# A change to a kernel

A Trainium2 kernel in raw Bass. Each change is traced through the code before it is run; then its result is given, and at the end why.

## The inputs

The reference program's inputs, by name, type and shape:

~~~text
x: float32 [64, 128, 128]
ctx_1024: float32 [64, 77, 128]
fside_BxSxS2_0: float32 [64, 128, 77]
mask_BxSxS2_ik1: int32 [64, 128, 77]
g_xattn: float32 [1]
g_ffn: float32 [1]
L0_xattn_wq_k: float32 [128, 128]
L0_xattn_wq_b: float32 [128]
L0_xattn_wk_k: float32 [128, 128]
L0_xattn_wk_b: float32 [128]
L0_xattn_wv_k: float32 [128, 128]
L0_xattn_wv_b: float32 [128]
L0_xattn_wo_k: float32 [128, 128]
L0_xattn_wo_b: float32 [128]
L0_ffn_expert_sel: float32 [32, 128]
L0_ffn_keys: float32 [32, 128, 64]
L0_ffn_values: float32 [32, 64, 128]
~~~

## The kernel

This version passes the check below. Parts that the changes do not touch are left out, as marked.

~~~python
from contextlib import ExitStack
import numpy as np
import concourse.bass as bass
from concourse import mybir
F32 = mybir.dt.float32
F16 = mybir.dt.float16
BF16 = mybir.dt.bfloat16
I32 = mybir.dt.int32
U16 = mybir.dt.uint16
ALU = mybir.AluOpType
ACT = mybir.ActivationFunctionType
AX = mybir.AxisListType
ABSMAX = bass.bass_isa.ReduceOp.absmax
P = 128
B, S, D = 64, 128, 128
KEYS = 77
H, DH = 16, 8
QUADS = 4
KMAIN = 64
KREM = KEYS - KMAIN
HALF = H // 2
EXPERTS, FE, TOP = 32, 64, 4
BLOCKS = EXPERTS * FE // P
TILES = 4
GROUPS = B // TILES
GT = TILES * P
UNROLL = 4
LAG = 4
NEAR = 6
FAR_CUT = 2
X_CUTS = [0, 8, 16, 40, 64]
EARLY = 40
MID = 7
FIRST = 24
MAIN_STEP = P + 2 * DH
CTX_COLS = 2 * P
REM_STEP = P + HALF * DH
EPS = 1e-5
HIDDEN_SHIFT = 2.0 ** -5
SCALED_EXP = 12
LEAST_EXP = 20
EXP_MASK = 0x7F800000
CHUNKS = [("rem", 0), ("main", 0), ("main", 1), ("main", 2),
          ("main", 3), ("rem", 1), ("main", 4), ("main", 5),
          ("main", 6), ("main", 7)]
SETS = [CHUNKS[0:4], CHUNKS[4:8], CHUNKS[8:10]]
def build(nc, x, ctx_in, fside, mask, g_xattn, g_ffn, wq, bq, wk, bk, wv, bv, wo, bo,
          expert_sel, keys, values, ident_c, headmask_c, remmask_c, gatesel_c, restart_c, out, gates_dram):
    with ExitStack() as stack:
        def sb(name, shape, dt=F32):
            return stack.enter_context(nc.sbuf_tensor(name, shape, dt))
        def sem(name):
            return stack.enter_context(nc.semaphore(name))
        def sems(name, n):
            return [sem(f"{name}{i}") for i in range(n)]
        ps = stack.enter_context(nc.psum_tensor("ps", [P, 8, 512], F32))
        bank_ct, bank_proj, bank_lg, bank_pt, bank_o = 0, 1, (2, 3), (4, 5, 6), 7
        bank_sg, bank_xy, bank_u, bank_g, bank_y = 2, 1, (3, 0), (4, 5), (6, 7)
        ident = sb("ident", [P, P])
        identb = sb("identb", [P, P], BF16)
        headmask = sb("headmask", [P, 4])
        remmask = sb("remmask", [P, P])
        gates_all = sb("gates_all", [EXPERTS, GT])
        gates_far = sb("gates_far", [P, BLOCKS - NEAR, GT])
        gatesel = sb("gatesel", [96, EXPERTS, FE], U16)
        restart = sb("restart", [P, P])
        wq_sb, wk_sb, wv_sb, wo_sb = (sb(n, [P, P]) for n in ("wq_sb", "wk_sb", "wv_sb", "wo_sb"))
        wo_g = sb("wo_g", [P, P])
        bias_q, bias_k, bias_qs = sb("bias_q", [P, 1]), sb("bias_k", [P, 1]), sb("bias_qs", [P, 1])
        bv_rows, bo_rows = sb("bv_rows", [P, P]), sb("bo_rows", [P, P])
        bv_rem, bo_g = sb("bv_rem", [P, P]), sb("bo_g", [P, P])
        gates_in, gates_tanh = sb("gates_in", [P, 2]), sb("gates_tanh", [P, 2])
        keys_raw = sb("keys_raw", [P, EXPERTS * FE])
        values_raw = sb("values_raw", [P, BLOCKS * P])
        keys_hi, keys_lo = sb("keys_hi", [P, EXPERTS * FE], F16), sb("keys_lo", [P, EXPERTS * FE], F16)
        values_hi, values_lo = sb("values_hi", [P, BLOCKS * P], F16), sb("values_lo", [P, BLOCKS * P], F16)
        selT = sb("selT", [P, EXPERTS])
        sel_hi, sel_lo = sb("sel_hi", [P, EXPERTS], F16), sb("sel_lo", [P, EXPERTS], F16)
        magn, magn_all = sb("magn", [P, 3]), sb("magn_all", [P, 3])
        magn_exp = sb("magn_exp", [P, 3], I32)
        scaled = sb("scaled", [P, 2, P])
        scale_w, unscale_w = sb("scale_w", [P, 3]), sb("unscale_w", [P, 3])
        neg_unscale_sel, y_scale = sb("neg_unscale_sel", [P, 1]), sb("y_scale", [P, 2])
        x_all = sb("x_all", [P, B, D])
        bn1, bn2 = sb("bn1", [P, B, 6]), sb("bn2", [P, B, 6])
        mean1, mean2 = sb("mean1", [P, B]), sb("mean2", [P, B])
        rstd1, rstd2 = sb("rstd1", [P, B]), sb("rstd2", [P, B])
        norm_tmp = sb("norm_tmp", [P, 8, B])
        ctxT = sb("ctxT", [P, 2, CTX_COLS])
        prob_g = sb("prob_g", [P, 2, KEYS])
        mask_in = sb("mask_in", [P, 2, KEYS], I32)
        negm = sb("negm", [P, 2, KEYS])
        xn = sb("xn", [P, 2, D])
        ct = sb("ct", [P, 2, 2 * P])
        qT = sb("qT", [P, 2, P])
        kv = sb("kv", [P, 2, KEYS + 2 * P])
        kblk = sb("kblk", [P, 2, 4, KEYS])
        vmain = sb("vmain", [P, 2, HALF * MAIN_STEP])
        vrem_m, vrem = sb("vrem_m", [P, 2, P]), sb("vrem", [P, 2, 2 * REM_STEP])
        soft = sb("soft", [P, 2, H, KEYS])
        negmax, sums = sb("negmax", [P, 2, H]), sb("sums", [P, 2, H])
        rsum = sb("rsum", [P, 2, H])
        wmain, wrem = sb("wmain", [P, 2, H, KMAIN]), sb("wrem", [P, 2, 2, P])
        wT = sb("wT", [P, 2, len(CHUNKS), P])
        rexp = sb("rexp", [P, H, DH])
        oT = sb("oT", [P, P])
        xb = sb("xb", [P, 2, D])
        x2 = sb("x2", [P, TILES, D])
        x2_hi, x2_lo = sb("x2_hi", [P, 2, GT], F16), sb("x2_lo", [P, 2, GT], F16)
        egate, gate = sb("egate", [P, TILES, EXPERTS]), sb("gate", [P, TILES, EXPERTS])
        dgate = sb("dgate", [P, TILES, EXPERTS])
        best = sb("best", [P, TILES, 8])
        above, equal = sb("above", [P, TILES, EXPERTS]), sb("equal", [P, TILES, EXPERTS])
        n_above, rank = sb("n_above", [P, TILES]), sb("rank", [P, TILES, EXPERTS])
        rank2, taken = sb("rank2", [P, TILES, EXPERTS]), sb("taken", [P, TILES, EXPERTS])
        kept, gsel = sb("kept", [P, TILES, EXPERTS]), sb("gsel", [P, TILES, EXPERTS])
        grest1, grest2 = sb("grest1", [P, TILES, EXPERTS]), sb("grest2", [P, TILES, EXPERTS])
        gparts = sb("gparts", [P, TILES, 3, EXPERTS], BF16)
        gT = sb("gT", [96, 2, GT], BF16)
        relu_u = sb("relu_u", [P, 2, GT])
        hid = sb("hid", [P, LAG, GT])
        hid_hi, hid_lo = sb("hid_hi", [P, LAG, GT], F16), sb("hid_lo", [P, LAG, GT], F16)
        yT, y_out = sb("yT", [P, GT]), sb("y_out", [P, 2, TILES, D])
        weights_in, small_in = sem("weights_in"), sem("small_in")
        x_in = sems("x_in", len(X_CUTS) - 1)
        keys_in, values_in, late_in = sem("keys_in"), sem("values_in"), sem("late_in")
        zeroed, vzeroed, tanh_done, gated_w = sem("zeroed"), sem("vzeroed"), sem("tanh_done"), sem("gated_w")
        bn1_ready = sem("bn1_ready")
        ctx_ld, g_ld, mask_ld = sems("ctx_ld", 2), sems("g_ld", 2), sems("mask_ld", 2)
        negm_ready, xn_ready = sem("negm_ready"), sem("xn_ready")
        ct_done, ct_copied, proj_done = sem("ct_done"), sem("ct_copied"), sem("proj_done")
        q_ready, k_copied, v_copied = sem("q_ready"), sem("k_copied"), sem("v_copied")
        kblk_ready, vmain_ready = sem("kblk_ready"), sem("vmain_ready")
        vremm_ready, vrem_ready = sem("vremm_ready"), sem("vrem_ready")
        lg_done, lg_masked = sems("lg_done", QUADS), sems("lg_masked", QUADS)
        max_ready = sems("max_ready", 2)
        shifted, exp_done = sem("shifted"), sems("exp_done", 2)
        sumb_ready, rsum_ready = sem("sumb_ready"), sem("rsum_ready")
        w_ready = sems("w_ready", 2)
        pt_done, pt_copied = sems("pt_done", 3), sems("pt_copied", 3)
        rexp_ready, pv_done, oT_ready = sem("rexp_ready"), sem("pv_done"), sem("oT_ready")
        r_done, xb_ready, x1_ready = sem("r_done"), sem("xb_ready"), sem("x1_ready")
        bn2_ready = sem("bn2_ready")
        var_ready, root_done, rstd_ready = sems("var_ready", 5), sems("root_done", 5), sems("rstd_ready", 5)
        sel_split, scaled_ready, keys_split = sem("sel_split"), sem("scaled_ready"), sem("keys_split")
        magn_ready, magn_shared, exp_ready = sem("magn_ready"), sem("magn_shared"), sem("exp_ready")
        scale_ready, unscale_ready, yscale_ready = sem("scale_ready"), sem("unscale_ready"), sem("yscale_ready")
        x2_ready, xt_done, xhi_ready, xlo_ready = sem("x2_ready"), sem("xt_done"), sem("xhi_ready"), sem("xlo_ready")
        sel_done, egate_ready, gate_steps = sem("sel_done"), sem("egate_ready"), sem("gate_steps")
        gparts_ready, gt_done, gt_ready = sem("gparts_ready"), sem("gt_done"), sem("gt_ready")
        u_done, gb_done, relu_done, hid_ready = sem("u_done"), sem("gb_done"), sem("relu_done"), sem("hid_ready")
        hhi_ready, hlo_ready, down_done = sem("hhi_ready"), sem("hlo_ready"), sem("down_done")
        y_copied, yt_done, y_ready = sem("y_copied"), sem("yt_done"), sem("y_ready")
        stored = sems("stored", 2)
        gates_summed, gates_copied, gates_stored = sem("gates_summed"), sem("gates_copied"), sem("gates_stored")
        far_in = sems("far_in", (BLOCKS - NEAR) // FAR_CUT)
        gate_rest, identb_ready = sem("gate_rest"), sem("identb_ready")
        GATE_STEPS = 12
        def after(eng, semaphore, n):
            if not (isinstance(n, int) and n <= 0):
                eng.wait_ge(semaphore, n)
        def batch(t):
            return 0 <= t < B if isinstance(t, int) else True
        def group(i):
            return 0 <= i < GROUPS if isinstance(i, int) else True
        def steps(eng, step, extra, early=lambda t: None):
            def peeled(first, last):
                for t in range(first, last):
                    step(t, t % 2, lambda d: (t + d) // 2 + 1)
                    extra(t)
            def looped(first, last, also):
                with eng.Fori(first, last) as i:
                    for j in range(UNROLL):
                        step(i * UNROLL + j, j % 2, lambda d: i * (UNROLL // 2) + ((j + d) // 2 + 1))
                        also(i * UNROLL + j)
            peeled(-2, UNROLL)
            looped(1, MID, early)
            peeled(MID * UNROLL, (MID + 1) * UNROLL)
            looped(MID + 1, B // UNROLL - 1, lambda t: None)
            peeled(B - UNROLL, B + 2)
        def bodies(eng, body):
            for i in range(3):
                body(i, i % 2)
            with eng.Fori(1, GROUPS // 2 - 1) as k:
                body(k * 2 + 1, 1)
                body(k * 2 + 2, 0)
            body(GROUPS - 1, 1)
        block = stack.enter_context(nc.Block())
        @block.sync
        def _(sp):
            sp.dma_start(x_all[:, 0:X_CUTS[1], :], x[:, 0:X_CUTS[1], :]).then_inc(x_in[0], 16)
            for dst, src in ((ident, ident_c), (wq_sb, wq), (wk_sb, wk), (wv_sb, wv), (wo_sb, wo),
                             (remmask, remmask_c), (headmask, headmask_c)):
                sp.dma_start(dst[:], src).then_inc(weights_in, 16)
            column = lambda v: v.rearrange("(d a) -> d a", a=1)
            everywhere = lambda v, m: v.rearrange("(a d) -> a d", a=1).broadcast_to([P, m])
            sp.dma_start(bias_q[:], column(bq)).then_inc(small_in, 16)
            sp.dma_start(bias_k[:], column(bk)).then_inc(small_in, 16)
            sp.dma_start(bv_rows[:], everywhere(bv, D)).then_inc(small_in, 16)
            sp.dma_start(bo_rows[:], everywhere(bo, D)).then_inc(small_in, 16)
            sp.dma_start(gates_in[:, 0:1], everywhere(g_xattn, 1)).then_inc(small_in, 16)
            sp.dma_start(gates_in[:, 1:2], everywhere(g_ffn, 1)).then_inc(small_in, 16)
            def load(t, p):
                row = bass.ds(t, 1)
                after(sp, proj_done, t - 1)
                sp.dma_start(ctxT[:, p, :], ctx_in[row].rearrange("o d k -> (o d) k")).then_inc(ctx_ld[p], 16)
                after(sp, negm_ready, t - 1)
                sp.dma_start(mask_in[:, p, :], mask[row].rearrange("o s k -> (o s) k")).then_inc(mask_ld[p], 16)
                after(sp, w_ready[1], t - 1)
                sp.dma_start(prob_g[:, p, :], fside[row].rearrange("o s k -> (o s) k")).then_inc(g_ld[p], 16)
            load(0, 0)
            load(1, 1)
            load(2, 0)
            load(3, 1)
            with sp.Fori(1, B // UNROLL) as i:
                for j in range(UNROLL):
                    load(i * UNROLL + j, j % 2)
            outr = out.rearrange("(g j) s d -> s g j d", j=TILES)
            def spread(i):
                sp.wait_ge(gates_copied, i + 1)
                after(sp, hid_ready, i * BLOCKS)
                sp.dma_start(gates_dram, gates_all[:]).then_inc(gates_stored, 16)
                sp.wait_ge(gates_stored, (i + 1) * 16)
                by_half = gates_dram.rearrange("(f h) n -> h f n", h=2)
                for c in range((BLOCKS - NEAR) // FAR_CUT):
                    for h in range(2):
                        f = NEAR + c * FAR_CUT
                        src = by_half[h:h + 1, f:f + FAR_CUT, :].broadcast_to([FE, FAR_CUT, GT])
                        sp.dma_start(gates_far[h * FE:(h + 1) * FE, c * FAR_CUT:(c + 1) * FAR_CUT, :], src).then_inc(far_in[c], 16)
            def store(i, p):
                sp.wait_ge(y_ready, i + 1)
                sp.dma_start(outr[:, bass.ds(i, 1)].rearrange("s g j d -> s (g j) d"), y_out[:, p]).then_inc(stored[p], 16)
            spread(0)
            with sp.Fori(0, GROUPS // 2 - 1) as k:
                spread(k * 2 + 1)
                store(k * 2, 0)
                spread(k * 2 + 2)
                store(k * 2 + 1, 1)
            spread(GROUPS - 1)
            store(GROUPS - 2, 0)
            store(GROUPS - 1, 1)
            for p in range(2):
                sp.wait_ge(stored[p], 16 * (GROUPS // 2))
        @block.tensor
        def _(pe):
            def warm(n):
                for _ in range(n):
                    pe.matmul(ps[:, bank_o, 0:2 * P], wrem[:, 0, 0, :], wrem[:, 1].rearrange("p m k -> p (m k)"),
                              start=True, stop=True)
            pe.wait_ge(zeroed, 1)
            warm(9)
            pe.wait_ge(weights_in, 16 * 7)
            def step(t, p, used):
                q = 1 - p
                if batch(t):
                    pe.wait_ge(q_ready, t + 1)
                    pe.wait_ge(kblk_ready, t + 1)
                def logits(r):
                    if r >= 2:
                        pe.wait_ge(lg_masked[r - 2], t + 1)
                    else:
                        after(pe, lg_masked[r + 2], t)
                    rows = slice(32 * r, 32 * r + 32)
                    pe.matmul(ps[:, bank_lg[r % 2], 0:4 * KEYS], qT[rows, p, :],
                              kblk[rows, p].rearrange("p a b -> p (a b)"),
                              start=True, stop=True).then_inc(lg_done[r], 1)
                def turn(n, u):
                    pe.wait_ge(w_ready[0], u + 1)
                    if n > 0:
                        pe.wait_ge(w_ready[1], u + 1)
                    after(pe, pt_copied[n], u)
                    for c, (kind, m) in enumerate(SETS[n]):
                        src = wrem[:, q, m, :] if kind == "rem" else \
                            wmain[:, q, 2 * m:2 * m + 2, :].rearrange("p a b -> p (a b)")
                        last = pe.transpose(ps[:, bank_pt[n], c * P:(c + 1) * P], src, ident[:])
                    last.then_inc(pt_done[n], 1)
                def heads(u, sets):
                    for n in sets:
                        pe.wait_ge(pt_copied[n], u + 1)
                        for c, (kind, m) in enumerate(SETS[n]):
                            lhsT = vrem[:, p, m * P:(m + 1) * P] if kind == "rem" else vmain[:, p, m * P:(m + 1) * P]
                            last = pe.matmul(ps[:, bank_o, 0:P], lhsT, wT[:, p, 4 * n + c, :],
                                             start=(n == 0 and c == 0), stop=(4 * n + c == len(CHUNKS) - 1))
                    if n == len(SETS) - 1:
                        last.then_inc(pv_done, 1)
                if batch(t):
                    logits(0)
                    logits(1)
                if batch(t + 1):
                    pe.wait_ge(ct_copied, t + 2)
                    pe.wait_ge(ctx_ld[q], used(1) * 16)
                    after(pe, v_copied, t + 1)
                    o = ps[:, bank_proj, :]
                    pe.matmul(o[:, 0:P], wq_sb[:], ct[:, q, 0:P], start=True, stop=True)
                    pe.matmul(o[:, P:P + KEYS], wk_sb[:], ctxT[:, q, KMAIN:KMAIN + KEYS], start=True, stop=True)
                    pe.matmul(o[:, P + KEYS:2 * P + KEYS], ctxT[:, q, 0:P], wv_sb[:], start=True, stop=True)
                    pe.matmul(o[:, 2 * P + KEYS:3 * P + KEYS], ctxT[:, q, P:2 * P], wv_sb[:],
                              start=True, stop=True).then_inc(proj_done, 1)
                after(pe, ct_copied, t + 2)
                if batch(t + 2):
                    pe.wait_ge(xn_ready, t + 3)
                    last = pe.transpose(ps[:, bank_ct, 0:P], xn[:, p, :], ident[:])
                if batch(t - 2):
                    pe.wait_ge(rexp_ready, t - 1)
                    last = pe.transpose(ps[:, bank_ct, P:2 * P], rexp[:].rearrange("p h d -> p (h d)"), ident[:])
                last.then_inc(ct_done, 1)
                if batch(t - 2):
                    pe.wait_ge(vmain_ready, t - 1)
                    pe.wait_ge(vrem_ready, t - 1)
                    after(pe, x1_ready, t - 2)
                    heads(t - 2, [0])
                if batch(t):
                    logits(2)
                    logits(3)
                if batch(t - 2):
                    heads(t - 2, [1, 2])
                if batch(t - 1):
                    turn(0, t - 1)
                    turn(1, t - 1)
                    turn(2, t - 1)
                if batch(t - 2):
                    pe.wait_ge(oT_ready, t - 1)
                    pe.wait_ge(gated_w, 3)
                    pe.matmul(ps[:, bank_o, 2 * P:3 * P], oT[:], wo_g[:], start=True, stop=True).then_inc(r_done, 1)
            def turn_x(i):
                pe.wait_ge(x2_ready, i + 1)
                if isinstance(i, int) and i == 0:
                    pe.wait_ge(v_copied, B)
                after(pe, gates_copied, i)
                for j in range(TILES):
                    last = pe.transpose(ps[:, bank_xy, j * P:(j + 1) * P], x2[:, j, :], ident[:])
                last.then_inc(xt_done, 1)
            def select(i, p):
# ... lines 334 to 339 left out
                for j in range(TILES):
                    o = ps[:, bank_sg, j * EXPERTS:(j + 1) * EXPERTS]
                    hi, lo = x2_hi[:, p, j * P:(j + 1) * P], x2_lo[:, p, j * P:(j + 1) * P]
                    pe.matmul(o, hi, sel_hi[:], start=True, stop=False)
                    pe.matmul(o, hi, sel_lo[:], start=False, stop=False)
                    last = pe.matmul(o, lo, sel_hi[:], start=False, stop=True)
                last.then_inc(sel_done, 1)
            def turn_g(i):
                pe.wait_ge(gparts_ready, i + 1)
                if isinstance(i, int) and i == 0:
                    pe.wait_ge(identb_ready, 1)
                pe.wait_ge(egate_ready, i + 1)
                o = ps[0:96, bank_sg, 0:GT // 2].bitcast(BF16)
                for j in range(TILES):
                    last = pe.transpose(o[:, j * P:(j + 1) * P], gparts[:, j].rearrange("p a e -> p (a e)"),
                                        identb[:])
                last.then_inc(gt_done, 1)
            def up(i, f, p):
                n = i * BLOCKS + f
                if isinstance(i, int) and i == 0 and f == 0:
                    pe.wait_ge(lg_masked[3], B)
                    pe.wait_ge(ct_copied, B + 4)
                    for r in range(2):
                        pe.wait_ge(pt_copied[r], B)
                    pe.wait_ge(keys_split, 2 * BLOCKS)
                    pe.wait_ge(late_in, 16 * 2)
                after(pe, relu_done, n - 1)
                w = slice(f * P, (f + 1) * P)
                o = ps[:, bank_u[f % 2], :]
                pe.matmul(o, keys_hi[:, w], x2_hi[:, p, :], start=True, stop=False)
                pe.matmul(o, keys_hi[:, w], x2_lo[:, p, :], start=False, stop=False)
                pe.matmul(o, keys_lo[:, w], x2_hi[:, p, :], start=False, stop=True).then_inc(u_done, 1)
                if f >= NEAR:
                    return
                after(pe, hid_ready, n - 1 if f > 1 else n - BLOCKS + NEAR - 1)
                pe.matmul(ps[:, bank_g[f % 2], :], gatesel[:, 2 * f:2 * f + 2, :].rearrange("p e f -> p (e f)").bitcast(BF16),
                          gT[:, p, :], start=True, stop=True).then_inc(gb_done, 1)
            def down(i, f, p):
                n = i * BLOCKS + f
                pe.wait_ge(hhi_ready, n + 1)
                pe.wait_ge(hlo_ready, n + 1)
                w, s = slice(f * P, (f + 1) * P), f % LAG
                if f == 0:
                    after(pe, y_copied, i - 1)
                    if isinstance(i, int) and i == 0:
                        pe.wait_ge(pt_copied[2], B)
                    if isinstance(i, int) and i == 1:
                        pe.wait_ge(x1_ready, B)
                o = ps[:, bank_y[p], :]
                pe.matmul(o, values_hi[:, w], hid_hi[:, s, :], start=(f == 0), stop=False)
                pe.matmul(o, values_lo[:, w], hid_hi[:, s, :], start=False, stop=False)
                pe.matmul(o, values_hi[:, w], hid_lo[:, s, :], start=False, stop=(f == BLOCKS - 1)).then_inc(down_done, 1)
            def sum_gates(i, p):
                if isinstance(i, int) and i == 0:
                    pe.wait_ge(xlo_ready, 1)
                after(pe, y_ready, i - 1)
                pe.matmul(ps[0:EXPERTS, bank_xy, :], gatesel[:, :, 0].bitcast(BF16), gT[:, p, :],
                          start=True, stop=True).then_inc(gates_summed, 1)
            def turn_y(i):
                pe.wait_ge(y_copied, i + 1)
                pe.wait_ge(xlo_ready, min(i + 3, GROUPS) if isinstance(i, int) else i + 3)
                after(pe, y_ready, i)
                for j in range(TILES):
                    last = pe.transpose(ps[:, bank_xy, j * P:(j + 1) * P], yT[:, j * P:(j + 1) * P], ident[:])
                last.then_inc(yt_done, 1)
            def body(i, p):
                pe.wait_ge(gt_ready, i + 1)
                for f in range(BLOCKS):
                    up(i, f, p)
                    if f >= LAG:
                        down(i, f - LAG, p)
                    elif group(i - 1):
                        down(i - 1, BLOCKS + f - LAG, 1 - p)
                    if f == 8 and group(i - 1):
                        turn_y(i - 1)
                    if f == 0:
                        sum_gates(i, p)
                    if group(i + 1):
                        if f == 2:
                            turn_x(i + 1)
                        if f == 5:
                            select(i + 1, 1 - p)
                        if f == 13:
                            turn_g(i + 1)
            def extra(t):
                if t == -2:
                    warm(4)
                if t == B - 2:
                    turn_x(0)
                if t == B - 1:
                    select(0, 0)
                if t == B + 1:
                    turn_g(0)
            steps(pe, step, extra)
            bodies(pe, body)
            for f in range(BLOCKS - LAG, BLOCKS):
                down(GROUPS - 1, f, 1)
            turn_y(GROUPS - 1)
        @block.scalar
        def _(act):
            def root(n, first, last):
                act.wait_ge(var_ready[n], 7)
                act.activation(norm_tmp[:, 5, first:last], norm_tmp[:, 4, first:last], ACT.Sqrt).then_inc(root_done[n], 1)
            root(0, X_CUTS[0], X_CUTS[1])
            def load_x(c):
                cut = slice(X_CUTS[c], X_CUTS[c + 1])
                act.dma_start(x_all[:, cut, :], x[:, cut, :]).then_inc(x_in[c], 16)
            act.wait_ge(small_in, 16 * 6)
            load_x(1)
            act.activation(gates_tanh[:], gates_in[:], ACT.Tanh).then_inc(tanh_done, 1)
            act.activation(bias_qs[:], bias_q[:], ACT.Copy, scale=DH ** -0.5).then_inc(tanh_done, 1)
            act.wait_ge(tanh_done, 2)
            def step(t, p, used):
                q = 1 - p
                def copy_set(n, u):
                    act.wait_ge(pt_done[n], u + 1)
                    after(act, pv_done, u - 1)
                    w = len(SETS[n]) * P
                    act.copy(wT[:, q, 4 * n:4 * n + len(SETS[n]), :].rearrange("p c k -> p (c k)"),
                             ps[:, bank_pt[n], 0:w]).then_inc(pt_copied[n], 1)
                def exponentials(first, last):
                    for h in range(first, last):
                        v = act.activation(soft[:, p, h, :], soft[:, p, h, :], ACT.Exp,
                                           bias=negmax[:, p, h:h + 1], accum_out=sums[:, p, h:h + 1])
                    v.then_inc(exp_done[0], 1)
                if batch(t + 1):
                    act.wait_ge(proj_done, t + 2)
                    after(act, kblk_ready, t)
                    act.activation(kv[:, q, 0:KEYS], ps[:, bank_proj, P:P + KEYS], ACT.Identity,
                                   bias=bias_k[:, 0:1]).then_inc(k_copied, 1)
                    after(act, lg_done[3], t)
                    act.activation(qT[:, q, :], ps[:, bank_proj, 0:P], ACT.Identity, scale=DH ** -0.5,
                                   bias=bias_qs[:, 0:1]).then_inc(q_ready, 1)
                    after(act, vmain_ready, t)
                    after(act, vremm_ready, t)
                    act.copy(kv[:, q, KEYS:], ps[:, bank_proj, P + KEYS:P + KEYS + 2 * P]).then_inc(v_copied, 1)
                act.wait_ge(ct_done, t + 3)
                after(act, proj_done, min(t + 1, B) if isinstance(t, int) else t + 1)
                after(act, oT_ready, t - 3)
                cols = slice(0 if batch(t + 2) else P, 2 * P if batch(t - 2) else P)
                act.copy(ct[:, p, cols], ps[:, bank_ct, cols]).then_inc(ct_copied, 1)
                if batch(t):
                    act.wait_ge(max_ready[0], t + 1)
                    after(act, rsum_ready, t - 1)
                    exponentials(0, HALF)
                if batch(t):
                    act.wait_ge(shifted, t + 1)
                    o = soft[:, p, HALF:H, :].rearrange("p h k -> p (h k)")
                    act.activation(o, o, ACT.Exp).then_inc(exp_done[1], 1)
                if batch(t - 1):
                    act.wait_ge(rsum_ready, t)
                    after(act, ct_done, t + 3)
                    act.copy(rexp[:], rsum[:, q, :, None].broadcast_to([P, H, DH])).then_inc(rexp_ready, 1)
                    for n in range(3):
                        copy_set(n, t - 1)
            def copy_x(i, p):
                act.wait_ge(xt_done, i + 1)
                after(act, u_done, (i - 1) * BLOCKS + 1)
                act.copy(x2_hi[:, p, :], ps[:, bank_xy, :]).then_inc(xhi_ready, 1)
            def gate_exp(i):
                act.wait_ge(sel_done, i + 1)
                after(act, gate_steps, (i - 1) * GATE_STEPS + 1)
                act.activation(egate[:].rearrange("p j e -> p (j e)"), ps[:, bank_sg, 0:TILES * EXPERTS],
                               ACT.Exp, scale=neg_unscale_sel[:, 0:1]).then_inc(egate_ready, 1)
            def copy_g(i, p):
                act.wait_ge(gt_done, i + 1)
                after(act, gb_done, i * NEAR)
                act.copy(gT[:, p, :], ps[0:96, bank_sg, 0:GT // 2].bitcast(BF16)).then_inc(gt_ready, 1)
            def copy_gates(i):
                act.wait_ge(gates_summed, i + 1)
                after(act, gates_stored, i * 16)
                act.copy(gates_all[:], ps[0:EXPERTS, bank_xy, :]).then_inc(gates_copied, 1)
            def relu(i, f):
                n = i * BLOCKS + f
                act.wait_ge(u_done, n + 1)
                after(act, hid_ready, n - 1)
                act.activation(relu_u[:, f % 2, :], ps[:, bank_u[f % 2], :], ACT.Relu).then_inc(relu_done, 1)
            def high(i, f):
                n = i * BLOCKS + f
                act.wait_ge(hid_ready, n + 1)
                after(act, down_done, n - LAG + 1)
                act.copy(hid_hi[:, f % LAG, :], hid[:, f % LAG, :]).then_inc(hhi_ready, 1)
            def copy_y(i, p):
                act.wait_ge(down_done, (i + 1) * BLOCKS)
                after(act, yt_done, i)
                act.activation(yT[:], ps[:, bank_y[p], :], ACT.Copy, scale=y_scale[:, 1:2]).then_inc(y_copied, 1)
            def body(i, p):
                for f in range(BLOCKS):
                    relu(i, f)
                    if f > 0:
                        high(i, f - 1)
                    elif group(i - 1):
                        high(i - 1, BLOCKS - 1)
                    if f == 5 and group(i - 1):
                        copy_y(i - 1, 1 - p)
                    if f == 1:
                        copy_gates(i)
                    if isinstance(i, int) and i == 0 and f == 2:
                        root(3, FIRST, B)
                    if group(i + 1):
                        if f == 3:
                            copy_x(i + 1, 1 - p)
                        if f == 6:
                            gate_exp(i + 1)
                        if f == 14:
                            copy_g(i + 1, 1 - p)
            def extra(t):
                if t == -1:
                    load_x(2)
                if t == 0:
                    act.dma_start(keys_raw[:], keys).then_inc(keys_in, 16)
                if t == 1:
                    act.dma_start(values_raw[:], values).then_inc(values_in, 16)
                    act.dma_start(selT[:], expert_sel).then_inc(values_in, 16)
                if t == 2:
                    load_x(3)
                    root(1, X_CUTS[1], EARLY)
                if t == 3:
                    act.dma_start(restart[:], restart_c).then_inc(late_in, 16)
                    act.dma_start(gatesel[:].rearrange("p e f -> p (e f)"), gatesel_c).then_inc(late_in, 16)
                if t == MID * UNROLL:
                    root(4, EARLY, B)
                    root(2, 0, FIRST)
                if t == B - 2:
                    copy_x(0, 0)
                if t == B - 1:
                    act.wait_ge(unscale_ready, 2)
                    act.wait_ge(yscale_ready, 2)
                    gate_exp(0)
                if t == B + 1:
                    copy_g(0, 0)
            steps(act, step, extra)
            bodies(act, body)
            high(GROUPS - 1, BLOCKS - 1)
            copy_y(GROUPS - 1, 1)
        @block.vector
        def _(dve):
            dve.memset(wrem[:], 0.0).then_inc(zeroed, 1)
            def token_stats(first, last):
                for b in range(first, last):
                    dve.bn_stats(bn1[:, b, :], x_all[:, b, :]).then_inc(bn1_ready, 1)
            def late_stats(b):
                row = bass.ds(b, 1)
                dve.bn_stats(bn1[:, row, :].rearrange("p o d -> p (o d)"),
                             x_all[:, row, :].rearrange("p o d -> p (o d)")).then_inc(bn1_ready, 1)
            def variance(n, bn, mean, first, last):
                cut, done = slice(first, last), var_ready[n]
                mean_sum, mean_diff, sq_sum, sq_diff, var_eps = (norm_tmp[:, k, cut] for k in range(5))
                me, qe, mo, qo = (bn[:, cut, k] for k in (1, 2, 4, 5))
                dve.tensor_tensor(mean_sum, me, mo, ALU.add).then_inc(done, 1)
                dve.tensor_tensor(mean_diff, me, mo, ALU.subtract).then_inc(done, 1)
                dve.tensor_tensor(sq_sum, qe, qo, ALU.add).then_inc(done, 1)
                dve.wait_ge(done, 1)
                dve.tensor_scalar(mean[:, cut], mean_sum, 0.5, None, ALU.mult).then_inc(done, 1)
                dve.wait_ge(done, 2)
                dve.scalar_tensor_tensor(sq_diff, mean_diff, 0.25, mean_diff, ALU.mult, ALU.mult).then_inc(done, 1)
                dve.wait_ge(done, 5)
                dve.scalar_tensor_tensor(var_eps, sq_sum, 1.0 / D, sq_diff, ALU.mult, ALU.add).then_inc(done, 1)
                dve.wait_ge(done, 6)
                dve.tensor_scalar(var_eps, var_eps, EPS, None, ALU.add).then_inc(done, 1)
            def rstd(n, out, first, last):
                cut, ready = slice(first, last), rstd_ready[n]
                var_eps, root, y, z = (norm_tmp[:, k, cut] for k in range(4, 8))
                dve.wait_ge(root_done[n], 1)
                dve.reciprocal(y, root).then_inc(ready, 1)
                dve.wait_ge(ready, 1)
                dve.tensor_tensor(z, y, y, ALU.mult).then_inc(ready, 1)
                dve.wait_ge(ready, 2)
                dve.tensor_tensor(z, z, var_eps, ALU.mult).then_inc(ready, 1)
                dve.wait_ge(ready, 3)
                dve.tensor_scalar(z, z, -0.5, 1.5, ALU.mult, ALU.add).then_inc(ready, 1)
                dve.wait_ge(ready, 4)
                dve.tensor_tensor(out[:, cut], y, z, ALU.mult).then_inc(ready, 1)
                dve.wait_ge(ready, 5)
            dve.wait_ge(x_in[0], 16)
            token_stats(X_CUTS[0], X_CUTS[1])
            dve.wait_ge(bn1_ready, X_CUTS[1])
            variance(0, bn1, mean1, X_CUTS[0], X_CUTS[1])
            rstd(0, rstd1, X_CUTS[0], X_CUTS[1])
            dve.wait_ge(vzeroed, 2)
            def step(t, p, used):
                q = 1 - p
                def norm(u, up):
                    after(dve, ct_done, u - 1)
                    b = bass.ds(u, 1)
                    dve.tensor_scalar(xn[:, up, :], x_all[:, b, :].rearrange("p o d -> p (o d)"), mean1[:, b], rstd1[:, b],
                                      ALU.subtract, ALU.mult).then_inc(xn_ready, 1)
                def masked(r):
                    dve.wait_ge(lg_done[r], t + 1)
                    dve.tensor_tensor(soft[:, p, 4 * r:4 * r + 4, :],
                                      ps[:, bank_lg[r % 2], 0:4 * KEYS].rearrange("p (h k) -> p h k", h=4),
                                      negm[:, p, None, :].broadcast_to([P, 4, KEYS]), ALU.add).then_inc(lg_masked[r], 1)
                def negated_max(m):
                    dve.wait_ge(lg_masked[2 * m + 1], t + 1)
                    dve.tensor_reduce(negmax[:, p, HALF * m:HALF * m + HALF], soft[:, p, HALF * m:HALF * m + HALF, :],
                                      AX.X, ALU.max, negate=True).then_inc(max_ready[m], 1)
                if batch(t):
                    dve.wait_ge(negm_ready, t + 1)
                    after(dve, w_ready[1], t - 1)
                    masked(0)
                    masked(1)
                    after(dve, exp_done[0], t - 1)
                    negated_max(0)
                if batch(t - 1):
                    dve.wait_ge(exp_done[1], t)
                    dve.tensor_reduce(sums[:, q, HALF:H], soft[:, q, HALF:H, :], AX.X, ALU.add).then_inc(sumb_ready, 1)
                if batch(t):
                    masked(2)
                if batch(t - 1):
                    dve.wait_ge(sumb_ready, t)
                    dve.wait_ge(exp_done[0], t)
                    after(dve, rexp_ready, t - 2)
                    dve.reciprocal(rsum[:, q, :], sums[:, q, :]).then_inc(rsum_ready, 1)
                if isinstance(t, int) and t == -2:
# ... lines 654 to 659 left out
                if batch(t - 2):
                    dve.wait_ge(pv_done, t - 1)
                    dve.wait_ge(ct_copied, t + 3)
                    after(dve, r_done, t - 2)
                    dve.tensor_tensor(oT[:], ps[:, bank_o, 0:P], ct[:, p, P:2 * P], ALU.mult).then_inc(oT_ready, 1)
                if batch(t):
                    dve.wait_ge(max_ready[1], t + 1)
                    dve.tensor_tensor(soft[:, p, HALF:H, :], soft[:, p, HALF:H, :],
                                      negmax[:, p, HALF:H, None].broadcast_to([P, HALF, KEYS]), ALU.add).then_inc(shifted, 1)
                if batch(t - 2):
                    b = bass.ds(t - 2, 1)
                    dve.wait_ge(r_done, t - 1)
                    dve.wait_ge(xb_ready, t - 1)
                    dve.tensor_tensor(x_all[:, b, :].rearrange("p o d -> p (o d)"), ps[:, bank_o, 2 * P:3 * P], xb[:, p, :],
                                      ALU.add).then_inc(x1_ready, 1)
                    dve.wait_ge(x1_ready, t - 1)
# ... lines 676 to 687 left out
            def magnitude(n, src):
                dve.tensor_reduce(magn[:, n:n + 1], src[:], AX.X, ALU.max,
                                  apply_absolute_value=True).then_inc(magn_ready, 1)
            def scales():
                dve.wait_ge(magn_shared, 1)
# ... lines 693 to 710 left out
            def normed(i):
                after(dve, xt_done, i)
                for j in range(TILES):
                    b = bass.ds(i * TILES + j, 1)
                    v = dve.tensor_scalar(x2[:, j, :], x_all[:, b, :].rearrange("p o d -> p (o d)"), mean2[:, b],
                                          rstd2[:, b], ALU.subtract, ALU.mult)
                v.then_inc(x2_ready, 1)
            def low_x(i, p):
                dve.wait_ge(xhi_ready, i + 1)
                after(dve, u_done, (i - 1) * BLOCKS + 1)
                dve.tensor_tensor(x2_lo[:, p, :], ps[:, bank_xy, :], x2_hi[:, p, :], ALU.subtract).then_inc(xlo_ready, 1)
            def chain(i, k):
                dve.wait_ge(gate_steps, i * GATE_STEPS + k)
            def gates(i):
                dve.wait_ge(egate_ready, i + 1)
                dve.tensor_scalar(dgate[:], egate[:], 1.0, None, ALU.add).then_inc(gate_steps, 1)
                chain(i, 1)
                dve.reciprocal(gate[:], dgate[:]).then_inc(gate_steps, 1)
                chain(i, 2)
            def gates_top(i):
                fourth = best[:, :, TOP - 1:TOP].broadcast_to([P, TILES, EXPERTS])
                for j in range(TILES):
                    v = dve.max(best[:, j, :], gate[:, j, :])
                v.then_inc(gate_steps, 1)
                chain(i, 3)
                dve.tensor_tensor(above[:], gate[:], fourth, ALU.is_gt).then_inc(gate_steps, 1)
                dve.tensor_tensor(equal[:], gate[:], fourth, ALU.is_equal).then_inc(gate_steps, 1)
            def gates_more(i):
                chain(i, 4)
                dve.tensor_reduce(n_above[:], above[:], AX.X, ALU.add).then_inc(gate_steps, 1)
                chain(i, 5)
                if isinstance(i, int) and i == 0:
                    dve.wait_ge(late_in, 16 * 2)
                dve.tensor_tensor_scan(rank[:].rearrange("p j e -> p (j e)"), restart[:],
                                       equal[:].rearrange("p j e -> p (j e)"), 0.0, ALU.mult, ALU.add).then_inc(gate_steps, 1)
                chain(i, 7)
                dve.tensor_tensor(rank2[:], rank[:], n_above[:, :, None].broadcast_to([P, TILES, EXPERTS]),
                                  ALU.add).then_inc(gate_steps, 1)
            def gates_kept(i):
                chain(i, 8)
                dve.scalar_tensor_tensor(taken[:], rank2[:], float(TOP), equal[:], ALU.is_le, ALU.mult).then_inc(gate_steps, 1)
                chain(i, 9)
                dve.tensor_tensor(kept[:], taken[:], above[:], ALU.add).then_inc(gate_steps, 1)
                chain(i, 10)
                after(dve, gt_done, i)
                dve.tensor_tensor(gsel[:], kept[:], gate[:], ALU.mult).then_inc(gate_steps, 1)
            def split_gates(i):
                chain(i, 11)
                dve.tensor_copy(gparts[:, :, 0, :], gsel[:]).then_inc(gate_steps, 1)
                chain(i, 12)
                dve.tensor_tensor(grest1[:], gsel[:], gparts[:, :, 0, :], ALU.subtract).then_inc(gate_rest, 1)
            def split_more(i):
                dve.wait_ge(gate_rest, i * 3 + 1)
                dve.tensor_copy(gparts[:, :, 1, :], grest1[:]).then_inc(gate_rest, 1)
                dve.wait_ge(gate_rest, i * 3 + 2)
                dve.tensor_tensor(grest2[:], grest1[:], gparts[:, :, 1, :], ALU.subtract).then_inc(gate_rest, 1)
                dve.wait_ge(gate_rest, i * 3 + 3)
                dve.tensor_copy(gparts[:, :, 2, :], grest2[:]).then_inc(gparts_ready, 1)
            def hidden(i, f):
                n = i * BLOCKS + f
                dve.wait_ge(relu_done, n + 1)
                if f < NEAR:
                    dve.wait_ge(gb_done, i * NEAR + (f + 1))
                    g = ps[:, bank_g[f % 2], :]
                else:
                    dve.wait_ge(far_in[(f - NEAR) // FAR_CUT], (i + 1) * 32)
                    g = gates_far[:, f - NEAR, :]
                after(dve, hlo_ready, n - LAG + 1)
                dve.tensor_tensor(hid[:, f % LAG, :], relu_u[:, f % 2, :], g, ALU.mult).then_inc(hid_ready, 1)
            def residual(i, p, uses):
                dve.wait_ge(yt_done, i + 1)
                after(dve, stored[p], uses * 16)
                dve.tensor_tensor(y_out[:, p], ps[:, bank_xy, :].rearrange("p (j d) -> p j d", j=TILES),
                                  x_all[:, bass.ds(i * TILES, TILES), :], ALU.add).then_inc(y_ready, 1)
# ... lines 785 to 808 left out
            def extra(t):
                if t == -1:
                    dve.wait_ge(weights_in, 16 * 7)
                    dve.wait_ge(small_in, 16 * 6)
                    dve.wait_ge(tanh_done, 1)
                    dve.tensor_scalar(wo_g[:], wo_sb[:], gates_tanh[:, 0:1], None, ALU.mult).then_inc(gated_w, 1)
                    dve.tensor_scalar(bo_g[:], bo_rows[:], gates_tanh[:, 0:1], None, ALU.mult).then_inc(gated_w, 1)
                    dve.tensor_tensor(bv_rem[:], bv_rows[:], remmask[:], ALU.mult).then_inc(gated_w, 1)
                    dve.wait_ge(x_in[1], 16)
                    token_stats(8, 16)
                if t == 0:
                    dve.wait_ge(x_in[2], 16)
                    token_stats(16, 24)
                if t == 1:
                    token_stats(24, 32)
                    dve.wait_ge(keys_in, 16)
                    magnitude(0, keys_raw)
                if t == 2:
                    token_stats(32, EARLY)
                    dve.wait_ge(bn1_ready, EARLY)
                    variance(1, bn1, mean1, X_CUTS[1], EARLY)
                    dve.wait_ge(values_in, 16 * 2)
                    magnitude(1, values_raw)
                    magnitude(2, selT)
                if t == 3:
                    rstd(1, rstd1, X_CUTS[1], EARLY)
                    scales()
                    dve.wait_ge(x_in[3], 16)
                if t == MID * UNROLL:
                    dve.wait_ge(bn1_ready, B)
                    variance(4, bn1, mean1, EARLY, B)
                    dve.wait_ge(bn2_ready, FIRST)
                    variance(2, bn2, mean2, 0, FIRST)
                if t == MID * UNROLL + 1:
                    rstd(4, rstd1, EARLY, B)
                if t == MID * UNROLL + 2:
                    rstd(2, rstd2, 0, FIRST)
                if t == B - 3:
                    normed(0)
                if t == B - 2:
                    low_x(0, 0)
                if t == B - 1:
                    gates(0)
                    gates_top(0)
                if t == B:
                    gates_more(0)
                    gates_kept(0)
                    split_gates(0)
                    split_more(0)
                if t == B + 1:
                    dve.wait_ge(bn2_ready, B)
                    variance(3, bn2, mean2, FIRST, B)
# ... lines 861 to 870 left out
        def _(pool):
            pool.memset(vmain[:], 0.0).then_inc(vzeroed, 1)
            pool.memset(vrem[:], 0.0).then_inc(vzeroed, 1)
            pool.wait_ge(vzeroed, 2)
            pool.wait_ge(zeroed, 1)
            pool.wait_ge(weights_in, 16 * 7)
            pool.tensor_copy(identb[:], ident[:]).then_inc(identb_ready, 1)
            pool.wait_ge(gated_w, 3)
            def step(t, p, used):
                q = 1 - p
                def weights(m, u, up, uses):
                    hs = slice(HALF * m, HALF * m + HALF)
                    pool.wait_ge(exp_done[m], u + 1)
                    pool.wait_ge(g_ld[up], uses * 16)
                    after(pool, pt_done[2], u - 1)
                    pool.tensor_tensor(wmain[:, up, hs, :], soft[:, up, hs, 0:KMAIN],
                                       prob_g[:, up, None, 0:KMAIN].broadcast_to([P, HALF, KMAIN]), ALU.mult)
                    pool.tensor_tensor(wrem[:, up, m, 0:HALF * KREM].rearrange("p (h k) -> p h k", h=HALF),
                                       soft[:, up, hs, KMAIN:KEYS],
                                       prob_g[:, up, None, KMAIN:KEYS].broadcast_to([P, HALF, KREM]), ALU.mult).then_inc(w_ready[m], 1)
                if batch(t + 1):
                    pool.wait_ge(mask_ld[q], used(1) * 16)
                    after(pool, lg_masked[3], t)
                if batch(t - 1):
                    weights(1, t - 1, q, used(-1))
                if batch(t + 1):
                    pool.tensor_scalar(negm[:, q, :], mask_in[:, q, :], -1.0, 1e9, ALU.add, ALU.mult).then_inc(negm_ready, 1)
                    pool.wait_ge(k_copied, t + 2)
                    after(pool, lg_done[3], t)
                    pool.tensor_tensor(kblk[:, q], kv[:, q, None, 0:KEYS].broadcast_to([P, 4, KEYS]),
                                       headmask[:, :, None].broadcast_to([P, 4, KEYS]), ALU.mult).then_inc(kblk_ready, 1)
                if batch(t):
                    pool.wait_ge(v_copied, t + 1)
                    after(pool, vrem_ready, t - 1)
                    pool.tensor_tensor(vrem_m[:, p, :], kv[:, p, KEYS + P:KEYS + 2 * P], remmask[:], ALU.mult).then_inc(vremm_ready, 1)
                if batch(t - 2):
                    after(pool, x1_ready, t - 3)
                    pool.tensor_tensor(xb[:, p, :], x_all[:, bass.ds(t - 2, 1), :].rearrange("p o d -> p (o d)"), bo_g[:],
                                       ALU.add).then_inc(xb_ready, 1)
                if batch(t):
                    pool.wait_ge(vremm_ready, t + 1)
                    after(pool, pv_done, t - 1)
                    halves = lambda v: v.rearrange("p (m w) -> p m w", m=2)
                    pool.tensor_tensor(halves(vrem[:, p, :])[:, :, 0:HALF * DH], halves(vrem_m[:, p, :]), halves(bv_rem[:]),
                                       ALU.add).then_inc(vrem_ready, 1)
                    weights(0, t, p, used(0))
            def split_part(i, cut, part):
                n = part // 2
                src, hi, lo = ((keys_raw, keys_hi, keys_lo), (values_raw, values_hi, values_lo))[n]
                if part % 2 == 0:
                    scale = scale_w[:, n:n + 1].broadcast_to([P, P])
                    pool.tensor_tensor(hi[:, cut], src[:, cut], scale, ALU.mult)
                    pool.tensor_tensor(scaled[:, n, :], src[:, cut], scale, ALU.mult).then_inc(scaled_ready, 1)
                else:
                    pool.wait_ge(scaled_ready, i * 2 + (n + 1))
                    pool.tensor_tensor(lo[:, cut], scaled[:, n, :], hi[:, cut], ALU.subtract).then_inc(keys_split, 1)
            def body(i, p):
                for f in range(BLOCKS):
                    n = i * BLOCKS + f
                    pool.wait_ge(hid_ready, n + 1)
                    pool.wait_ge(hhi_ready, n + 1)
                    after(pool, down_done, n - LAG + 1)
                    pool.tensor_tensor(hid_lo[:, f % LAG, :], hid[:, f % LAG, :], hid_hi[:, f % LAG, :],
                                       ALU.subtract).then_inc(hlo_ready, 1)
            def extra(t):
                if t == 2:
                    pool.wait_ge(magn_ready, 3)
                    pool.partition_all_reduce(magn_all[:], magn[:], P, ABSMAX).then_inc(magn_shared, 1)
                if t == 3:
                    pool.wait_ge(scale_ready, 1)
# ... lines 941 to 954 left out
_INS = ["x", "ctx_1024", "fside_BxSxS2_0", "mask_BxSxS2_ik1", "g_xattn", "g_ffn",
        "L0_xattn_wq_k", "L0_xattn_wq_b", "L0_xattn_wk_k", "L0_xattn_wk_b", "L0_xattn_wv_k", "L0_xattn_wv_b",
        "L0_xattn_wo_k", "L0_xattn_wo_b", "L0_ffn_expert_sel", "L0_ffn_keys", "L0_ffn_values"]
def shape_constants():
    part, col = np.arange(P)[:, None], np.arange(P)[None, :]
    headmask = (part % 32 // DH == np.arange(4)[None, :]).astype(np.float32)
    remmask = (part // KREM == col // DH % HALF).astype(np.float32)
    own = np.arange(96)[:, None] % EXPERTS == np.arange(EXPERTS * FE)[None, :] // FE
    gatesel = ((own * HIDDEN_SHIFT).astype(np.float32).view(np.uint32) >> 16).astype(np.uint16)
    restart = np.broadcast_to((col % EXPERTS != 0), (P, P)).astype(np.float32)
    return {"c_ident": np.eye(P, dtype=np.float32), "c_headmask": headmask, "c_remmask": remmask,
            "c_gatesel": gatesel, "c_restart": np.ascontiguousarray(restart)}
def kernel(**inputs):
# ... lines 968 to 972 left out
    rem = np.tile(ctx[:, :, KMAIN:], (1, 1, HALF - 1))
# ... lines 974 to 980 left out
    args = [nc.dram_tensor(n, a.shape, mybir.dt.from_np(a.dtype), kind="ExternalInput").ap() for n, a in arrays.items()]
    out = nc.dram_tensor("out_0", (B, S, D), F32, kind="ExternalOutput").ap()
    gates_dram = nc.dram_tensor("gates_dram", (EXPERTS, GT), F32, kind="Internal").ap()
# ... lines 984 to 987 left out
~~~

## The check

Each version is built for the chip and then run in the instruction-level simulator with its race detector on. The run must end, and the outputs must be finite and agree with the reference within bounds. A version can fail by a data race, a semaphore race, a deadlock, NaN or inf, wrong values, a read of memory that it has not written, or a refusal by the build. The simulator fills memory that was never written with NaN and refuses most reads of bytes that still belong to an earlier tile.

## Change 1, to the kernel above

~~~diff
--- before.py
+++ after.py
@@ -57,6 +57,7 @@
         bank_ct, bank_proj, bank_lg, bank_pt, bank_o = 0, 1, (2, 3), (4, 5, 6), 7
         bank_sg, bank_xy, bank_u, bank_g, bank_y = 2, 1, (3, 0), (4, 5), (6, 7)
         ident = sb("ident", [P, P])
+        zeros = sb("zeros", [P, 2 * P])
         identb = sb("identb", [P, P], BF16)
         headmask = sb("headmask", [P, 4])
         remmask = sb("remmask", [P, P])
@@ -124,6 +125,7 @@
         weights_in, small_in = sem("weights_in"), sem("small_in")
         x_in = sems("x_in", len(X_CUTS) - 1)
         keys_in, values_in, late_in = sem("keys_in"), sem("values_in"), sem("late_in")
+        zeros_ready = sem("zeros_ready")
         zeroed, vzeroed, tanh_done, gated_w = sem("zeroed"), sem("vzeroed"), sem("tanh_done"), sem("gated_w")
         bn1_ready = sem("bn1_ready")
         ctx_ld, g_ld, mask_ld = sems("ctx_ld", 2), sems("g_ld", 2), sems("mask_ld", 2)
@@ -245,10 +247,9 @@
         def _(pe):
             def warm(n):
                 for _ in range(n):
-                    pe.matmul(ps[:, bank_o, 0:2 * P], wrem[:, 0, 0, :], wrem[:, 1].rearrange("p m k -> p (m k)"),
-                              start=True, stop=True)
-            pe.wait_ge(zeroed, 1)
-            warm(9)
+                    pe.matmul(ps[:, bank_o, 0:2 * P], zeros[:, 0:P], zeros[:], start=True, stop=True)
+            pe.wait_ge(zeros_ready, 1)
+            warm(12)
             pe.wait_ge(weights_in, 16 * 7)
             def step(t, p, used):
                 q = 1 - p
@@ -424,6 +425,10 @@
             def extra(t):
                 if t == -2:
                     warm(4)
+                if t == -1:
+                    warm(2)
+                if t == 0:
+                    warm(2)
                 if t == B - 2:
                     turn_x(0)
                 if t == B - 1:
@@ -574,6 +579,7 @@
             copy_y(GROUPS - 1, 1)
         @block.vector
         def _(dve):
+            dve.memset(zeros[:], 0.0).then_inc(zeros_ready, 1)
             dve.memset(wrem[:], 0.0).then_inc(zeroed, 1)
             def token_stats(first, last):
                 for b in range(first, last):
~~~

### Trace

1. The diff, hunk by hunk.
 - `zeros = sb("zeros", [P, 2 * P])`: a new fp32 SBUF buffer, 1,024 bytes per partition.
 - `zeros_ready = sem("zeros_ready")`: one more semaphore.
 - `warm` now reads `zeros[:, 0:P]` and `zeros[:]` in place of `wrem`, and still writes `ps[:, bank_o, 0:2 * P]`, which is bank 7. The wait on `zeroed` becomes a wait on `zeros_ready`, and 9 matmuls become 12.
 - The PE `extra` adds `warm(2)` at t = -1 and at t = 0.
 - The vector queue begins with `dve.memset(zeros[:], 0.0).then_inc(zeros_ready, 1)`, ahead of the `wrem` memset.

2. Does `zeros` still fit? The Trainium skill's SBUF page gives about 208 KiB usable per partition, which is 212,992 bytes. In bytes, by declaration order:
 - `ident` to `restart`: 512+256+16+512+2048+20480+4096+512 = 28,432.
 - Weights, biases and gates through `gates_tanh`: 2048+512+12+1024+1024+16 = 4,636, giving 33,068.
 - Raw and split keys and values: 8192·4 = 32,768, giving 65,836. Selector, magnitude and scale buffers: 1,352, giving 67,188.
 - `x_all` 32,768, statistics 3072+1024, `norm_tmp` 2048, giving 106,100.
 - `ctxT` to `kblk`: 2048+1848+1024+2048+1024+2664+2464 = 13,120, giving 119,220.
 - `vmain` 9216, `vrem_m` and `vrem` 4096, `soft` 9856, maxima and sums 384, `wmain` and `wrem` 10,240, `wT` 10,240, giving 163,252.
 - `rexp`, `oT`, `xb`, `x2`, `x2_hi`/`x2_lo`: 512+512+1024+2048+4096 = 8,192, giving 171,444.
 - Routing buffers through `gT`: 9,104, giving 180,548. `relu_u`, `hid`, its halves, `yT` and `y_out`: 26,624, giving 207,172.
 - With `zeros`: 208,196. Rounding small tensors up to 32 bytes would add about 0.4 KiB, near 208,610. Some 4 KiB remain, so the allocation fits.

3. Semaphores. The printed declarations come to 118, counting 4 for `x_in`, 15 for the three variance sets and 5 for `far_in`. The new one makes 119, and the skill gives 256 per core. The few that a block may use do not alter this.

4. Operand legality. The stationary operand is [128, 128] fp32, the moving one [128, 256] fp32, both in SBUF at partition 0 with unit step. The output is 256 fp32 columns, 1,024 bytes inside bank 7's 2 KiB. The memset writes SBUF from the vector engine. All shapes equal those of the old warm matmul.

5. Who writes `zeros` before its first read? The DVE memset covers all 256 columns on all 128 partitions and carries the increment itself, so the increment marks completion. `pe.wait_ge(zeros_ready, 1)` stands ahead of `warm(12)`. That wait precedes every later warm call in the same queue. No other instruction writes `zeros`, so no write can follow a read. `zeros_ready` rises only once, from one instruction, so no other increment can satisfy the wait. The memset has no wait in front of it, so the wait always ends.

6. What did the removed PE wait on `zeroed` also protect? PE reads `wrem` in `turn`, through `src = wrem[:, q, m, :]`, 128 columns. Pool writes only `HALF * KREM` = 8·13 = 104 of them; columns 104 to 127 come solely from the DVE memset. A PE read with no ordering to that memset would be a race, so the chain has to be traced. Pool executes `pool.wait_ge(zeroed, 1)` before its first `step`. Its `weights` then increments `w_ready[m]` on the instruction that writes the `wrem` half. For u = 0, chunk ("rem", 0) is in `SETS[0]`, behind `w_ready[0] >= 1`; chunk ("rem", 1) is in `SETS[1]`, behind `w_ready[1] >= 1` too. Hence memset, `zeroed`, pool, `w_ready`, PE transpose is a complete chain. Slot 1 is covered by the same memset and by pool's same earlier wait. The padding is zero and ordered.

7. The opposite direction on `wrem`: the old warm matmuls read it and pool overwrote it later. Those reads are gone, so there is one hazard fewer. The `wrem` memset is now second on DVE, but pool still waits on its own semaphore, `zeroed`, which is incremented once.

8. Could the added warm calls overwrite live data in bank 7? By trip on PE:
 - t = -2: the `xn` transpose into bank 0, then `warm(4)` as before.
 - t = -1: projections for batch 0 into bank 1, the transpose into bank 0, then the new `warm(2)` into bank 7.
 - t = 0: `logits` into banks 2 and 3, projections, transpose, `logits(2)` and `logits(3)`, then the new `warm(2)`.
 - t = 1: `turn(0..2, 0)` into banks 4, 5 and 6.
 - t = 2: `heads(0, [0])` writes bank 7 columns 0 to 127 for the first time as data.
 No accumulation group is open in bank 7 at t = -1 or 0. At t = 2 the first chunk has `start=(n == 0 and c == 0)` true, which clears the bank's bits and overwrites. The PSUM page states that PE matmuls start and complete in program order, so the warm writes land first.

9. Is another engine in bank 7 at that time? The DVE readers are the `oT` product, behind `pv_done >= t - 1`, and the `x1` add, behind `r_done >= t - 1`, both under `batch(t - 2)`. `pv_done` first rises from the PE's last head matmul at t = 2, after all warm matmuls in the queue. ScalarE's printed reads touch banks 0, 1, 2, 4, 5 and 6 in the attention steps; it reads bank 7 only in `copy_y` as `bank_y[1]`, far later. The omitted DVE lines in `step` are not judged. No collision appears.

10. Do the calls recur? `extra` runs only in `peeled`, and `looped` calls `also`, which is `early`, defaulting to nothing for PE. The first peel covers -2 to 3, so each new branch fires exactly once. The extra matmuls carry no increment and wait on nothing, so all thresholds stay as they were and no cycle forms.

11. Weighing: no fault is met on the printed lines. The riskiest changed access is PE's `wrem` padding read without a direct wait on `zeroed`; it is closed by `pool.wait_ge(zeroed, 1)` followed by `w_ready`. The new bank 7 writes are closed by PE order and `start` at t = 2. The version is expected to pass with unchanged values.

Verdict before the run: it passes the check (chance of passing: 96 in 100).

### Result

The version passed the check.

## Why change 1 passed

A near version failed with a data race:

~~~text
RaceCondition: Single-core race (core 0)
WRITE(wrem) without proper synchronization with prior op READ(wrem) which is PE instruction #35, but this WRITE is only synchronized with PE instructions through #30.
Prior Instruction I-303 :  PE Matmult out=[dt.float32@ps_set+3584:[[4096, 128], [1, 256]]] in=[dt.float32@wrem_set+256:[[512, 128], [1, 256]], dt.float32@wrem_set:[[512, 128], [1, 128]]] start_tensor_calc=True stop_tensor_calc=True tile_size=(128, 128) tile_position=(0, 0) 
[cut]
~~~

From that version to this one:

~~~diff
--- before.py
+++ after.py
@@ -58,4 +58,5 @@
         bank_sg, bank_xy, bank_u, bank_g, bank_y = 2, 1, (3, 0), (4, 5), (6, 7)
         ident = sb("ident", [P, P])
+        zeros = sb("zeros", [P, 2 * P])
         identb = sb("identb", [P, P], BF16)
         headmask = sb("headmask", [P, 4])
@@ -125,4 +126,5 @@
         x_in = sems("x_in", len(X_CUTS) - 1)
         keys_in, values_in, late_in = sem("keys_in"), sem("values_in"), sem("late_in")
+        zeros_ready = sem("zeros_ready")
         zeroed, vzeroed, tanh_done, gated_w = sem("zeroed"), sem("vzeroed"), sem("tanh_done"), sem("gated_w")
         bn1_ready = sem("bn1_ready")
@@ -246,7 +248,6 @@
             def warm(n):
                 for _ in range(n):
-                    pe.matmul(ps[:, bank_o, 0:2 * P], wrem[:, 0, 0, :], wrem[:, 1].rearrange("p m k -> p (m k)"),
-                              start=True, stop=True)
-            pe.wait_ge(zeroed, 1)
+                    pe.matmul(ps[:, bank_o, 0:2 * P], zeros[:, 0:P], zeros[:], start=True, stop=True)
+            pe.wait_ge(zeros_ready, 1)
             warm(12)
             pe.wait_ge(weights_in, 16 * 7)
@@ -424,9 +425,9 @@
             def extra(t):
                 if t == -2:
-                    warm(3)
+                    warm(4)
                 if t == -1:
                     warm(2)
                 if t == 0:
-                    warm(3)
+                    warm(2)
                 if t == B - 2:
                     turn_x(0)
@@ -579,4 +580,5 @@
         @block.vector
         def _(dve):
+            dve.memset(zeros[:], 0.0).then_inc(zeros_ready, 1)
             dve.memset(wrem[:], 0.0).then_inc(zeroed, 1)
             def token_stats(first, last):
~~~

The easiest place to break is the `warm(2)` added at t = 0. It is followed by no PE increment that Pool awaits before its first `wrem` write.

In the near version warm still read `wrem`. Counting its PE matmuls and transposes: `warm(12)` is 1-12, the t = -2 transpose 13, `warm(3)` 14-16, the four projections at t = -1 17-20, a transpose 21, `warm(2)` 22-23; at t = 0 `logits(0)` and `logits(1)` 24-25, projections 26-29, the transpose 30, `logits(2)` and `logits(3)` 31-32, `warm(3)` 33-35.

Numbers #30 and #35 fit. The writer is likely Pool's `weights(0, t, p, used(0))` at t = 0. It waits on `exp_done[0]`, which ScalarE raises after `act.wait_ge(ct_done, t + 3)`, the transpose #30. It writes `wrem[:, 0, 0]`, the stationary operand of #35.

Here `pe.matmul(ps[:, bank_o, 0:2 * P], zeros[:, 0:P], zeros[:], start=True, stop=True)` reads a buffer written once, by a memset ordered by `pe.wait_ge(zeros_ready, 1)`. In the kernel before the change, warm ended at t = -2, before the transposes of t = -1 and t = 0 that Pool's chain covers.

The deciding rule, from message and code: an overwrite needs an ordering after every earlier read.

On a chip. No chip run of this version is shown, and a pass in the simulator leaves that open.

The trace in hindsight. Steps 5 and 7 decided it: `zeros` has one writer, ordered before the reads, "so no write can follow a read", and the warm reads of `wrem` are gone. The near version's message confirms that this was the live hazard. The last step ranked the `wrem` padding first instead; its chain through `zeroed` and `w_ready` is sound, but it is not what the near run broke on.

Recounted against the code: 208,196 bytes, 119 semaphores, 104 written columns, and each warm branch firing once. The pass settles that the allocation fits, and in the simulator that bank 7 is free at t = -1 and t = 0. Step 9 set aside the left-out vector lines; nothing in the result contradicts it.

To carry over. When dummy matmuls are added later in a PE queue, check whether another engine overwrites their operands after waiting only on an earlier PE instruction. Operands that are never rewritten remove that hazard.
